# A change to a kernel

A Trainium2 kernel in raw Bass. Each change is traced through the code before it is run; then its result is given, and at the end why.

## The inputs

From the reference program:

~~~python
kernel_name = 'mk_adaln_d2_jaxref_r8_d8c63c'
~~~

The reference program's inputs, by name, type and shape:

~~~text
L0_attn_x: float32 [16, 256, 128]
L0_attn_Wattn: float32 [128, 384]
L0_attn_battn: float32 [384]
L0_attn_Wproj: float32 [128, 128]
L0_attn_bproj: float32 [128]
L0_attn_embk: float32 [128, 8]
L0_attn_embv: float32 [128, 8]
L0_ffn_gate_w: float32 [128, 8]
L0_ffn_c_fc: float32 [8, 128, 512]
L0_ffn_fc_bias: float32 [8, 1, 512]
L0_ffn_c_proj: float32 [8, 512, 128]
L0_ffn_proj_bias: float32 [8, 1, 128]
L0_c: float32 [16, 128]
L0_wmod: float32 [128, 768]
L1_attn_wq: float32 [128, 128]
L1_attn_bq: float32 [128]
L1_attn_wk: float32 [128, 128]
L1_attn_bk: float32 [128]
L1_attn_wv: float32 [128, 128]
L1_attn_bv: float32 [128]
L1_attn_wo: float32 [128, 128]
L1_attn_bo: float32 [128]
L1_attn_wi1: float32 [64, 128]
L1_attn_bi1: float32 [64]
L1_attn_wi2: float32 [1, 64]
L1_attn_bi2: float32 [1]
L1_ffn_Wr: float32 [128, 8]
L1_ffn_br: float32 [8]
L1_ffn_Wi: float32 [8, 128, 512]
L1_ffn_bi: float32 [8, 512]
L1_ffn_Wg: float32 [8, 128, 512]
L1_ffn_bg: float32 [8, 512]
L1_ffn_Wo: float32 [8, 512, 128]
L1_ffn_bo: float32 [8, 128]
L1_ffn_gamma: float32 [8, 128]
L1_ffn_beta: float32 [8, 128]
L1_c: float32 [16, 128]
L1_wmod: float32 [128, 768]
~~~

## The kernel

This version passes the check below. Parts that the changes do not touch are left out, as marked.

~~~python
from contextlib import ExitStack
import concourse.bass as bass
from concourse import mybir
ALU = mybir.AluOpType
ACT = mybir.ActivationFunctionType
AX = mybir.AxisListType
F32 = mybir.dt.float32
I32 = mybir.dt.int32
U32 = mybir.dt.uint32
BF16 = mybir.dt.bfloat16
P = 128
B, T, C, H = 16, 256, 128, 16
# ... lines 13 to 26 left out
def view(ap, offset, dims):
    return bass.AP(ap.tensor, ap.offset + offset, [list(ap.ap[0])] + dims)
def wait(eng, sem, value):
    if isinstance(value, int) and value <= 0:
        return
    eng.wait_ge(sem, value)
def phase_semaphore(nc, k, name):
# ... lines 34 to 48 left out
def norm_phase(nc, k, name, layer, beside, r, counted):
    with ExitStack() as ctx:
        def sb(n, s, dt=F32):
            return ctx.enter_context(nc.sbuf_tensor(n + name, s, dt))
        def sem(n):
            return phase_semaphore(nc, k, n + name)
# ... lines 55 to 58 left out
        ps_out = ctx.enter_context(nc.psum_tensor("ps_out" + name, [P, 2, CH], F32))
        ps_rows = ctx.enter_context(nc.psum_tensor("ps_rows" + name, [P, 3, CH], F32))
# ... lines 61 to 149 left out
        def _(act):
# ... lines 151 to 154 left out
            def normalise(c):
                act.wait_ge(shift_ready, c // 2 + 1)
                wait(act, back, c - 2)
                for j in range(4):
                    t = 4 * c + j
                    m = act.activation(normed[:, c % 3, j * P:(j + 1) * P], k.x[:, t, :], ACT.Identity,
                                       scale=rstd[:, t:t + 1], bias=shift[:, t:t + 1])
                m.then_inc(norm_act, 1)
            def modulate(c):
                act.wait_ge(back, c + 1)
                for s in range(CH // T):
                    b = c * (CH // T) + s
                    m = act.activation(k.hT[:, b * T:(b + 1) * T], ps_out[:, c % 2, s * T:(s + 1) * T], ACT.Identity,
                                       scale=k.mod[:, layer, 3, b:b + 1], bias=k.mod[:, layer, 2, b:b + 1])
                m.then_inc(h_ready, 1)
            def copy_rows(c):
                act.wait_ge(rows_turned, 2 * c + 1)
                act.activation(r.rows[:, 4 * c:4 * c + 2, :], ps_rows[:, 2 * c % 3, 0:2 * (C + E)].rearrange("p (j c) -> p j c", j=2),
                               ACT.Copy).then_inc(r.rows_act, 1)
# ... lines 174 to 211 left out
def open_phase(nc, d, k, a):
    with ExitStack() as ctx:
        def sb(n, s, dt=F32):
            return ctx.enter_context(nc.sbuf_tensor(n, s, dt))
        def sem(n):
            return phase_semaphore(nc, k, n)
# ... lines 218 to 233 left out
        ps_g = ctx.enter_context(nc.psum_tensor("ps_g0", [P, 2, CH], F32))
        ps_h = ctx.enter_context(nc.psum_tensor("ps_h0", [P, 2, CH], F32))
        ps_q = ctx.enter_context(nc.psum_tensor("ps_q0", [P, CH], F32))
        ps_k = ctx.enter_context(nc.psum_tensor("ps_k0", [P, CH], F32))
        ps_v = ctx.enter_context(nc.psum_tensor("ps_v0", [P, CH], F32))
        ps_m = ctx.enter_context(nc.psum_tensor("ps_m0", [P, CH], F32))
# ... lines 240 to 428 left out
        def _(act):
            def modulate(n):
# ... lines 431 to 433 left out
                for s in range(CH // T):
                    b = n * (CH // T) + s
                    m = act.activation(k.hT[:, b * T:(b + 1) * T], ps_h[:, n % 2, s * T:(s + 1) * T], ACT.Identity,
                                       scale=k.mod[:, 0, 1, b:b + 1], bias=k.mod[:, 0, 0, b:b + 1])
# ... lines 438 to 442 left out
            def normalise(n):
                act.wait_ge(shift_ready, n + 1)
                wait(act, back, n - 1)
                for j in range(4):
                    t = 4 * n + j
                    m = act.activation(normed[:, n % 2, j * P:(j + 1) * P], x_rows[:, t, :], ACT.Identity,
                                       scale=rstd[:, t:t + 1], bias=shift[:, t:t + 1])
# ... lines 450 to 454 left out
            act.activation(cond_exp[:, :, :], cond[:, :, :], ACT.Exp, scale=-1.0).then_inc(exp_ready, 1)
# ... lines 456 to 465 left out
            act.activation(flip_v[:, :], ps_v[:, P:P + HD], ACT.Copy).then_inc(flip_copied, 1)
# ... lines 467 to 555 left out
def rel_attention_phase(nc, k, a):
    with ExitStack() as ctx:
        def sb(n, s, dt=F32):
            return ctx.enter_context(nc.sbuf_tensor(n, s, dt))
        def sem(n):
            return phase_semaphore(nc, k, n)
# ... lines 562 to 570 left out
        gates, wproj = sb("gates0", [P, 2, 2, C]), sb("wproj_b0", [P, 2, C])
        stats = sb("stats_x0", [P, 2, 6])
        warm = sb("warm1", [P, 1])
        ps_s = ctx.enter_context(nc.psum_tensor("ps_s", [P, GROUPS, CH], F32))
        ps_t = ctx.enter_context(nc.psum_tensor("ps_t", [P, 2, CH], F32))
        ps_r = ctx.enter_context(nc.psum_tensor("ps_r", [P, CH], F32))
        ps_y = ctx.enter_context(nc.psum_tensor("ps_y", [P, 2, T], F32))
# ... lines 578 to 580 left out
        inv_copied, y_ready, projd, added = (sem(n) for n in ("inv_copied", "y_ready", "projd", "added"))
# ... lines 582 to 588 left out
        def exists(m):
            return 0 <= m < PAIRS
# ... lines 591 to 618 left out
        def _(sp):
            def gate_rows(b):
                wait(sp, wproj_ready, b - 1)
                wait(sp, x_biased, b - 1)
                sp.dma_start(gates[:, b % 2, :, :], bass.AP(k.gate_dram.tensor, 6 * C * b, [[0, P], [1, 2 * C]])).then_inc(gates_in[b % 2], 16)
# ... lines 624 to 634 left out
        def _(pool):
            def values(b):
                wait(pool, folded, 2 * (b - 1))
                for ch in range(2):
                    m = pool.tensor_copy(view(v_diag[:, b % 2, ch, 0, :], 0, [[16 * HD, 4], [5 * HD, 4], [1, HD]]),
                                         view(a.v[:, (2 * b + ch) * C:(2 * b + ch + 1) * C], 0, [[QUADRANT, 4], [HD, 4], [1, HD]]))
                m.then_inc(v_ready, 1)
# ... lines 642 to 648 left out
            def gate_weights(b):
                pool.wait_ge(gates_in[b % 2], 16 * (b // 2 + 1))
                wait(pool, projd, b - 1)
                pool.tensor_tensor(wproj[:, b % 2, :], a.wproj[:, :], gates[:, b % 2, 0, :], ALU.mult).then_inc(wproj_ready, 1)
                xs = k.x[:, 2 * b:2 * b + 2, :]
                pool.tensor_tensor(xs, xs, view(gates[:, b % 2, 1, :], 0, [[0, 2], [1, C]]), ALU.add).then_inc(x_biased, 1)
# ... lines 655 to 661 left out
            values(0)
            for m in range(STEPS):
# ... lines 664 to 675 left out
                elif j == 2:
                    if 1 <= b < B:
                        values(b)
# ... lines 679 to 681 left out
        def _(pe):
# ... lines 683 to 709 left out
            def turn(m, part):
# ... lines 711 to 713 left out
                for u in range(part * half, min(n, half + part * half)):
# ... lines 715 to 734 left out
            def values(b, half):
                pe.wait_ge(copied, copies(NP * b + 2 * half + 2))
                pe.wait_ge(v_ready, b + 1)
                if half == 0:
                    wait(pe, added, b)
                for h in range(4):
                    for ch in range(half + 1):
                        for p in range(GROUPS):
                            pe.matmul(ps_y[rows(p), 0, P * half:P * (half + 1)], v_diag[:, b % 2, ch, 4 * p + h, :],
                                      view(probT[:, half + ch, p, 0, :], TB * h, [[QUADRANT, 16], [1, TB]]),
                                      start=half == 0 and h == 0, stop=False, skip_group_check=True)
            def denominators(b):
                pe.wait_ge(inv_spread, b + 1)
                for p in range(GROUPS):
                    x = pe.matmul(ps_y[rows(p), 1, :], a.head_rows[:, :, :], inv_diag[:, p, :, :],
                                  start=False, stop=True, skip_group_check=True)
                x.then_inc(inv_turned, 1)
# ... lines 752 to 766 left out
            for m in range(STEPS):
# ... lines 768 to 780 left out
                elif j == 1:
                    if tail:
                        values(b - 1, 0)
# ... lines 784 to 787 left out
                elif j == 2:
# ... lines 789 to 794 left out
                    if tail:
                        values(b - 1, 1)
                else:
                    if exists(m - 1):
                        turn(m - 1, 0)
                    if tail:
                        denominators(b - 1)
# ... lines 802 to 809 left out
        def _(dve):
# ... lines 811 to 831 left out
            def add(b):
                dve.wait_ge(projd, b + 1)
                dve.wait_ge(x_biased, b + 1)
                xs = k.x[:, 2 * b:2 * b + 2, :]
                dve.tensor_tensor(xs, ps_y[:, 0, :].rearrange("p (u c) -> p u c", u=2), xs, ALU.add).then_inc(added, 1)
            def statistics(b):
                dve.wait_ge(added, b + 1)
# ... lines 839 to 865 left out
        def _(act):
# ... lines 867 to 870 left out
            def copy(m):
                j, t = m % NP, turns(m)
                for unit in units(m):
                    act.wait_ge(turned, t + 1)
                    for row, to, n, ch, s in unit:
                        act.activation(probT[to:to + n, store(m, ch), :, (2 * j + s) % 4, :],
                                       ps_t[row:row + n, t % 2, :].rearrange("p (g c) -> p g c", g=GROUPS),
                                       ACT.Copy).then_inc(copied, 1)
                    t += 1
            def copy_rel(m):
                act.wait_ge(rel_done, m + 1)
                wait(act, rel_masked, m - 2)
                act.activation(rel_raw[:, m % 3, :], ps_r[:, 0:T], ACT.Copy).then_inc(rel_copied, 1)
            act.activation(warm[:, :], k.eps[:, 0:1], ACT.Exp)
            for m in range(STEPS):
# ... lines 886 to 888 left out
                if exists(m - 1):
                    copy(m - 1)
# ... lines 891 to 901 left out
        sp.dma_start(a.w_rows[:, i, :], d["L1_attn_" + name]).then_inc(a.w_in, 16)
    sp.dma_start(a.wi1_rows[:, :], d["L1_attn_wi1"]).then_inc(a.w_in, 16)
    sp.dma_start(a.bq[:, :], column("L1_attn_bq", P), allow_slow_non_contiguous=True).then_inc(a.w_in, 16)
    sp.dma_start(a.bi1[:, :], column("L1_attn_bi1", C // 2), allow_slow_non_contiguous=True).then_inc(a.w_in, 16)
    sp.dma_start(a.wi2[:, :], d["L1_attn_wi2"].rearrange("o p -> p o"), allow_slow_non_contiguous=True).then_inc(a.w_in, 16)
    sp.dma_start(a.bi2[:, :], bass.AP(d["L1_attn_bi2"].tensor, 0, [[0, P], [1, 1]]),
                 allow_slow_non_contiguous=True).then_inc(a.w_in, 16)
    for i, name in enumerate(("bk", "bv")):
        sp.dma_start(a.bkv[:, i * C:(i + 1) * C],
                     bass.AP(d["L1_attn_" + name].tensor, 0, [[0, P], [1, C]])).then_inc(a.w_in, 16)
    sp.wait_ge(a.w_in, 16 * 11)
TINY = 2.0 ** -126
def middle_phase(nc, k, r, a):
    with ExitStack() as ctx:
        def sb(n, s, dt=F32):
            return ctx.enter_context(nc.sbuf_tensor(n, s, dt))
        def sem(n):
            return phase_semaphore(nc, k, n)
        w_T = sb("w_T1", [P, 3 * C])
        wi1_T = sb("wi1_T", [P, C // 2])
# ... lines 922 to 928 stand in the diff
        std, rstd, shift = sb("std1", [P, NT]), sb("rstd1", [P, NT]), sb("shift1", [P, NT])
        normed = sb("normed1", [P, 2, CH])
        hT = sb("hT1", [P, 2, CH])
        hid = sb("hid1", [C // 2, 2, CH])
        imp_row = sb("imp_row", [P, NTOK])
        imp_col = sb("imp_col", [P, NT])
        compared = sb("compared", [P, 4, T])
        ps_out = ctx.enter_context(nc.psum_tensor("ps_out1", [P, CH], F32))
        ps_q = ctx.enter_context(nc.psum_tensor("ps_q1", [P, CH], F32))
# ... lines 938 to 943 stand in the diff
        rstd_ready, shift_ready, norm_done = sem("rstd_ready_m"), sem("shift_ready_m"), sem("norm_done_m")
        back, h_ready, const_ready = sem("back_m"), sem("h_ready_m"), sem("const_ready_m")
        w_turned, w_copied, wi2_ready, pool_step = sem("w_turned1"), sem("w_copied1"), sem("wi2_ready"), sem("pool_step_m")
        q_ready, kv_ready, hid_ready, imp_ready = sem("q_ready1"), sem("kv_ready1"), sem("hid_ready1"), sem("imp_ready1")
        q_copied, kv_copied, hid_copied, imp_copied = sem("q_copied1"), sem("kv_copied1"), sem("hid_copied1"), sem("imp_copied1")
        col_turned, col_ready, ranked, bq_ready = sem("col_turned"), sem("col_ready"), sem("ranked"), sem("bq_ready")
        block = ctx.enter_context(nc.Block())
        STEPS = NCH + 5
        def chunk(n):
            return 0 <= n < NCH
        @block.sync
        def _(sp):
            for n in range(LEAD, NCH):
                choice_rows(sp, k, r, n)
# ... lines 958 to 975 stand in the diff
            step(pool.memset(a.head_mask[:, :], 1.0))
            for p in range(4):
                m = a.head_mask[4 * HD * p:4 * HD * (p + 1), :]
                step(pool.affine_select(out=m, in_=m, compare_op=ALU.is_ge, fill=0.0, base=0,
                                        pattern=[[-HD, 4]], channel_multiplier=1))
                step(pool.affine_select(out=m, in_=m, compare_op=ALU.is_ge, fill=0.0, base=HD - 1,
                                        pattern=[[HD, 4]], channel_multiplier=-1))
# ... lines 983 to 989 stand in the diff
                pe.wait_ge(norm_done, n + 1)
                wait(pe, h_ready, n)
                for j in range(4):
                    m = pe.transpose(ps_out[:, j * P:(j + 1) * P], normed[:, n % 2, j * P:(j + 1) * P], k.ident[:, :])
                m.then_inc(back, 1)
            def hidden(n):
                pe.wait_ge(h_ready, n + 1)
                wait(pe, imp_copied, n)
                pe.matmul(ps_i[0:C // 2, :], wi1_T[:, :], hT[:, n % 2, :], start=True, stop=True).then_inc(hid_ready, 1)
            def queries(n):
                wait(pe, q_copied, n)
                pe.matmul(ps_q[:, :], w_T[:, 0:C], hT[:, n % 2, :], start=True, stop=True).then_inc(q_ready, 1)
            def keys_values(n, g):
                wait(pe, kv_copied, 2 * n + g)
                for j in range(2):
                    m = pe.matmul(ps_kv[:, j * 2 * C:(j + 1) * 2 * C], hT[:, n % 2, (2 * g + j) * P:(2 * g + j + 1) * P],
                                  w_T[:, C:3 * C], start=True, stop=True)
                m.then_inc(kv_ready, 1)
            def importance(n):
                pe.wait_ge(hid_copied, n + 1)
# ... lines 1010 to 1016 left out
                m.then_inc(col_turned, 1)
            for i in range(4):
                pe.transpose(ps_q[:, i * C:(i + 1) * C], a.w_rows[:, i, :], k.ident[:, :])
            pe.transpose(ps_kv[:, 0:C // 2], a.wi1_rows[:, :], k.ident[0:C // 2, 0:C // 2]).then_inc(w_turned, 1)
            for i in range(STEPS):
                if i == 3:
                    pe.wait_ge(w_copied, 3)
                    pe.wait_ge(wi2_ready, 1)
                if chunk(i - 3):
                    hidden(i - 3)
                    queries(i - 3)
                if chunk(i - 2):
                    to_columns(i - 2)
                if chunk(i - 4):
                    columns(i - 4)
                if chunk(i - 3):
                    keys_values(i - 3, 0)
                    importance(i - 3)
                if chunk(i - 3):
                    keys_values(i - 3, 1)
        @block.scalar
# ... lines 1038 to 1047 stand in the diff
                               bias=k.eps[:, 0:1]).then_inc(std_ready, 1)
            def normalize(n):
                act.wait_ge(shift_ready, n + 1)
                wait(act, back, n - 1)
                for j in range(4):
                    t = 4 * n + j
                    m = act.activation(normed[:, n % 2, j * P:(j + 1) * P], k.x[:, t, :], ACT.Identity,
                                       scale=rstd[:, t:t + 1], bias=shift[:, t:t + 1])
                m.then_inc(norm_done, 1)
            def modulate(n):
                act.wait_ge(back, n + 1)
                wait(act, kv_ready, 2 * (n - 1))
                for s in range(CH // T):
                    b = n * (CH // T) + s
                    m = act.activation(hT[:, n % 2, s * T:(s + 1) * T], ps_out[:, s * T:(s + 1) * T], ACT.Identity,
                                       scale=k.mod[:, 1, 1, b:b + 1], bias=k.mod[:, 1, 0, b:b + 1])
                m.then_inc(h_ready, 1)
            def rectify(n):
                act.wait_ge(hid_ready, n + 1)
                wait(act, imp_ready, n - 1)
                act.activation(hid[:, n % 2, :], ps_i[0:C // 2, :], ACT.Relu, bias=a.bi1[:, 0:1]).then_inc(hid_copied, 1)
            def queries(n):
                act.wait_ge(q_ready, n + 1)
                act.activation(a.qT[:, n * CH:(n + 1) * CH], ps_q[:, :], ACT.Identity, scale=QK_SCALE,
# ... lines 1072 to 1074 left out
                act.activation(imp_row[:, n * CH:(n + 1) * CH], ps_i[:, :], ACT.Identity, bias=a.bi2[:, 0:1]).then_inc(imp_copied, 1)
            act.wait_ge(w_turned, 1)
            act.activation(w_T[:, :], ps_q[:, 0:3 * C], ACT.Copy).then_inc(w_copied, 1)
            act.activation(a.wo_T[:, :], ps_q[:, 3 * C:4 * C], ACT.Copy).then_inc(w_copied, 1)
            act.activation(wi1_T[:, :], ps_kv[:, 0:C // 2], ACT.Copy).then_inc(w_copied, 1)
            weigh(0)
            weigh(1)
            act.wait_ge(bq_ready, 1)
            for i in range(STEPS):
                if chunk(i - 3):
                    rectify(i - 3)
                    queries(i - 3)
                if chunk(i - 2):
                    modulate(i - 2)
                if chunk(i + 2):
                    weigh(i + 2)
                if chunk(i - 3):
                    importance(i - 3)
                if chunk(i - 1):
                    deviation(i - 1)
                    normalize(i - 1)
# ... lines 1096 to 1101 stand in the diff
                for j in range(4):
                    m = dve.bn_stats(stats[:, j, :], k.x[:, 4 * n + j, :])
                m.then_inc(stats_ready, 1)
                dve.wait_ge(stats_ready, n + 1)
                dve.nop(nofuse=True)
                for j in range(4):
                    m = dve.bn_aggr(moments[:, 4 * n + j, :], stats[:, j, :])
                m.then_inc(var_ready, 1)
            def weigh(n):
                wait(dve, added, n - 1)
                for j in range(4):
# ... lines 1113 to 1119 stand in the diff
                dve.reciprocal(rstd[:, c], std[:, c]).then_inc(rstd_ready, 1)
                dve.wait_ge(rstd_ready, n + 1)
                dve.scalar_tensor_tensor(out=shift[:, c], in0=moments[:, c, 0], scalar=-1.0, in1=rstd[:, c],
                                         op0=ALU.mult, op1=ALU.mult).then_inc(shift_ready, 1)
            def keys_values(n, g):
                u = 2 * n + g
                dve.wait_ge(kv_ready, u + 1)
                dve.tensor_tensor(a.kv[:, 2 * u:2 * u + 2, :], ps_kv[:, :].rearrange("p (j c) -> p j c", j=2),
                                  view(a.bkv[:, :], 0, [[0, 2], [1, 2 * C]]), ALU.add).then_inc(kv_copied, 1)
            def rank(n):
                dve.wait_ge(col_turned, n + 1)
                if n == 0:
                    dve.wait_ge(const_ready, 1)
                dve.tensor_copy(imp_col[:, 4 * n:4 * n + 4], ps_col[:, 0:4]).then_inc(col_ready, 1)
                dve.wait_ge(col_ready, n + 1)
                wait(dve, ranked, n)
                dve.nop(nofuse=True)
                for j in range(4):
                    t = 4 * n + j
                    m = dve.scalar_tensor_tensor(out=compared[:, j, :], in0=imp_row[:, t // 2 * T:(t // 2 + 1) * T],
                                                 scalar=imp_col[:, t:t + 1], in1=before[:, t % 2, :],
# ... lines 1141 to 1159 left out
FLAT = 4 * KEPT
CHUNKS = -(-FLAT // P)
# ... lines 1162 to 1173 left out
def sparse_attention_phase(nc, k, a):
    with ExitStack() as ctx:
        def sb(n, s, dt=F32):
            return ctx.enter_context(nc.sbuf_tensor(n, s, dt))
        def sem(n):
            return phase_semaphore(nc, k, n)
# ... lines 1180 to 1183 left out
        v_flat = sb("v_flat1", [P, 3, CHUNKS, 4, 4 * HD])
# ... lines 1185 to 1187 left out
        probT = sb("probT1", [P, 2, CHUNKS, 4, T])
# ... lines 1189 to 1191 left out
        gates, wo = sb("gates1", [P, B, 2, C]), sb("wo_b1", [P, 2, C])
        ps_s = ctx.enter_context(nc.psum_tensor("ps_s1", [P, 4, CH], F32))
        ps_t = ctx.enter_context(nc.psum_tensor("ps_t1", [P, 2, CH], F32))
        ps_y = ctx.enter_context(nc.psum_tensor("ps_y1", [P, 2, T], F32))
        ps_g = ctx.enter_context(nc.psum_tensor("ps_g1", [P, CH], F32))
# ... lines 1197 to 1200 left out
        added, biased = sem("added1"), sem("biased1")
# ... lines 1202 to 1209 left out
        def exists(m):
            return 0 <= m < ROUNDS
# ... lines 1212 to 1214 left out
        def _(sp):
            sp.dma_start(gates[:, :, :, :].rearrange("p b i c -> p b (i c)"),
# ... lines 1217 to 1225 left out
        def _(pe):
            def gather(b):
# ... lines 1228 to 1230 left out
                wait(pe, added, b - 3)
# ... lines 1232 to 1246 left out
            def turn(m, parts):
                pe.wait_ge(expd, m + 1)
                for c in parts:
                    t = CHUNKS * m + c
# ... lines 1251 to 1255 left out
            def values(b, parts):
                pe.wait_ge(copied, 2 * CHUNKS * (b + 1))
                pe.wait_ge(v_in[b % 2], 16 * len(pieces) * (b // 2 + 1))
                wait(pe, y_ready, b)
                for c in parts:
                    for p in range(4):
                        pe.matmul(ps_y[group(p), 0, :], v_flat[:, b % 3, c, p, :], probT[:, b % 2, c, p, :],
                                  start=c == 0, stop=c == CHUNKS - 1, skip_group_check=True)
            def denominators(b):
                pe.wait_ge(inv_spread, b + 1)
                for u in range(2):
                    x = pe.transpose(ps_y[:, 1, u * P:(u + 1) * P], inv_wide[:, b % 2, u, :, :], k.ident[:, :])
                x.then_inc(y_done, 1)
            def project(b):
                pe.wait_ge(y_ready, b + 1)
                pe.wait_ge(wo_ready, b + 1)
                pe.wait_ge(k_copied, min(b + 4, B))
                pe.wait_ge(v_ready, min(b + 4, B))
                for u in range(2):
                    x = pe.matmul(ps_g[:, out_at + u * P:out_at + (u + 1) * P], y_T[:, b % 2, u * P:(u + 1) * P], wo[:, b % 2, :],
                                  start=True, stop=True, skip_group_check=True)
                x.then_inc(projd, 1)
            gather(0)
            for m in range(ROUNDS + 4):
# ... lines 1280 to 1285 stand in the diff
                    turn(m - 1, (0, 1))
                if u == 0 and b + 1 < B:
                    gather(b + 1)
                if u == 1 and 1 <= b <= B:
# ... lines 1290 to 1298 stand in the diff
                s = view(ps_s[:, 0, :], 0, [[CH, 4], [KEPT, 4], [1, KEPT]])
                dve.wait_ge(score, m + 1)
                dve.tensor_reduce(neg_max[:, m % 2, :, :], s, AX.X, ALU.max, negate=True).then_inc(maxed, 1)
                dve.wait_ge(maxed, m + 1)
                wait(dve, turned, CHUNKS * (m - 1))
                wait(dve, half_done, m - 1)
                dve.tensor_tensor(prob[:, m % 2, :, :, :], s, view(neg_max[:, m % 2, :, :], 0, [[4, 4], [1, 4], [0, KEPT]]),
                                  ALU.add).then_inc(subbed, 1)
            def row_sums(m):
                dve.wait_ge(quarter_done, m + 1)
                dve.tensor_reduce(row_sum[:, m // 2 % 2, m % 2, :], quartered[:, m % 2, :, :], AX.X, ALU.add).then_inc(summed, 1)
            def invert(b):
                dve.wait_ge(summed, 2 * (b + 1))
                dve.reciprocal(row_inv[:, b % 2, :, :], row_sum[:, b % 2, :, :]).then_inc(inv_ready, 1)
            def normalize(b):
                dve.wait_ge(inv_copied, b + 1)
                dve.tensor_tensor(y_T[:, b % 2, :], ps_y[:, 0, :], inv_y[:, :], ALU.mult).then_inc(y_ready, 1)
            def add(b):
                dve.wait_ge(projd, b + 1)
                dve.wait_ge(biased, b + 1)
                xs = k.x[:, 2 * b:2 * b + 2, :]
                dve.tensor_tensor(xs, ps_g[:, out_at:out_at + 2 * P].rearrange("p (u c) -> p u c", u=2), xs, ALU.add).then_inc(added, 1)
            for m in range(ROUNDS + 4):
                b, u = m // 2, m % 2
                if exists(m):
                    shift(m)
                if u == 0 and b >= 2:
                    normalize(b - 2)
                if u == 1 and b >= 2:
                    add(b - 2)
                if exists(m - 1):
                    row_sums(m - 1)
                if u == 0 and 1 <= b <= B:
                    invert(b - 1)
        @block.scalar
        def _(act):
            def split_values(b):
                act.wait_ge(gathered, b + 1)
                if b >= 2:
                    act.wait_ge(k_ready, b - 1)
                act.activation(k_rows[:, b % 2, :], ps_g[:, k_at:k_at + KEPT], ACT.Copy).then_inc(k_copied, 1)
                if b >= 2:
                    act.wait_ge(v_in[b % 2], 16 * len(pieces) * (b // 2))
                act.activation(v_rows[:, b % 2, :], ps_g[0:KEPT, v_at:v_at + C], ACT.Copy).then_inc(v_ready, 1)
            def exp(m):
# ... lines 1344 to 1352 stand in the diff
                                   ps_t[0:n, t % 2, :].rearrange("p (g q) -> p g q", g=4), ACT.Copy).then_inc(copied, 1)
            def copy_inv(b):
                act.wait_ge(y_done, b + 1)
                act.activation(inv_y[:, :], ps_y[:, 1, :], ACT.Copy).then_inc(inv_copied, 1)
            split_values(0)
            act.wait_ge(probs_clear, 1)
            for m in range(ROUNDS + 4):
                b, u = m // 2, m % 2
# ... lines 1361 to 1371 stand in the diff
                wait(pool, gathered, b - 1)
                for ch in range(2):
                    m = pool.tensor_scalar(select[:, b % 2, ch, :], a.places[:, :], a.rank[:, 2 * b + ch:2 * b + ch + 1], None,
                                           ALU.is_equal)
                m.then_inc(selected, 1)
            def spread(b):
                pool.wait_ge(k_copied, b + 1)
                wait(pool, score, 2 * (b - 1))
                pool.tensor_tensor(k_diag[:, b % 2, :, :], view(k_rows[:, b % 2, :], 0, [[0, 4], [1, KEPT]]),
                                   view(a.head_mask[:, :], 0, [[1, 4], [0, KEPT]]), ALU.mult).then_inc(k_ready, 1)
            def part_sums(m):
                pool.wait_ge(expd, m + 1)
                rows = prob[:, m % 2, :, :, :].rearrange("p g h r -> p (g h) r")
                wait(pool, quarter_done, m - 1)
                pool.tensor_tensor(halved[:, m % 2, :, :], rows[:, :, 0:HALF], rows[:, :, HALF:KEPT], ALU.add).then_inc(half_done, 1)
                pool.wait_ge(half_done, m + 1)
                wait(pool, summed, m - 1)
                pool.tensor_tensor(quartered[:, m % 2, :, :], halved[:, m % 2, :, 0:QUARTER], halved[:, m % 2, :, QUARTER:HALF],
                                   ALU.add).then_inc(quarter_done, 1)
            def widen(b):
                pool.wait_ge(inv_ready, b + 1)
# ... lines 1393 to 1395 left out
            def gate_weights(b):
# ... lines 1397 to 1399 left out
                pool.tensor_tensor(wo[:, b % 2, :], a.wo_T[:, :], gates[:, b, 0, :], ALU.mult).then_inc(wo_ready, 1)
                xs = k.x[:, 2 * b:2 * b + 2, :]
                pool.tensor_tensor(xs, xs, view(gates[:, b, 1, :], 0, [[0, 2], [1, C]]), ALU.add).then_inc(biased, 1)
# ... lines 1403 to 1406 left out
            pool.memset(probT[:, :, CHUNKS - 1, :, :], 0.0).then_inc(probs_clear, 1)
# ... lines 1408 to 1433 left out
KT = TOPK * NT
# ... lines 1435 to 1476 left out
def route_phase(nc, k, r, name, biased, capacity, weights):
    with ExitStack() as ctx:
        def sb(n, s, dt=F32):
            return ctx.enter_context(nc.sbuf_tensor(n + name, s, dt))
        def sem(n):
            return phase_semaphore(nc, k, n + name)
# ... lines 1483 to 1504 left out
        part_f = sb("part_f", [P, 2, KT])
# ... lines 1506 to 1511 left out
        ps = ctx.enter_context(nc.psum_tensor("ps_route" + name, [P, 3, CH], F32))
# ... lines 1513 to 1546 left out
        def _(act):
            act.wait_ge(gap_ready, 1)
            act.activation(gap[:, :], gap[:, :], ACT.Exp).then_inc(exp_ready, 1)
            for n in range(KT):
# ... lines 1551 to 1553 left out
                act.activation(column_hit[:, n % (2 * GROUP), :], column_eq[:, n // GROUP % 2, n % GROUP, :], ACT.Copy,
                               scale=choice_id[:, n:n + 1]).then_inc(column_ready, 1)
            act.wait_ge(placed, KT)
            act.activation(owner_T[:, :], ps[0:SC, 2, 0:P], ACT.Copy).then_inc(owner_copied, 1)
        @block.vector
        def _(dve):
# ... lines 1560 to 1588 left out
            step(dve.reciprocal(r.weight[:, 0:NT], best[:, :]))
            step(dve.tensor_tensor(r.weight[:, NT:KT], r.weight[:, 0:NT], gap[:, :], ALU.mult))
# ... lines 1591 to 1620 left out
            step(dve.tensor_copy(part_f[:, :, :], part_i[:, :, :]))
            for g in range(KT // GROUP):
                wait(dve, column_ready, GROUP * (g - 1))
                dve.tensor_tensor(column_eq[:, g % 2, :, :], view(column[:, :], 0, [[0, GROUP], [1, SC]]),
                                  view(part_f[:, 0, :], GROUP * g, [[1, GROUP], [0, SC]]), ALU.is_equal).then_inc(eq_ready, 1)
                wait(dve, placed, GROUP * (g - 1))
                dve.tensor_tensor(lane_hit[:, g % 2, :, :], view(lane[:, :], 0, [[0, GROUP], [1, P]]),
                                  view(part_f[:, 1, :], GROUP * g, [[1, GROUP], [0, P]]), ALU.is_equal).then_inc(lane_ready, 1)
# ... lines 1629 to 1637 left out
            if capacity is not None:
                step(dve.scalar_tensor_tensor(out=r.weight[:, :], in0=keep[:, :], scalar=float(capacity), in1=r.weight[:, :],
# ... lines 1640 to 1653 left out
def choice_rows(sp, k, r, n):
    for c in range(TOPK):
        first = c * NT + 4 * n
        sp.dma_start(r.got[:, c, 4 * n:4 * n + 4, :],
                     k.y_dram.rearrange("(n p) c -> p n c", p=P)[:, first:first + 4, :]).then_inc(r.rows_in[n], 16)
def expert_phase(nc, k, r, name, weights, gated, ahead):
# ... lines 1660 to 1663 left out
    with ExitStack() as ctx:
        def sb(n, s, dt=F32):
            return ctx.enter_context(nc.sbuf_tensor(n + name, s, dt))
        def sem(n):
            return phase_semaphore(nc, k, n + name)
# ... lines 1669 to 1675 left out
        act2 = sb("act2", [P, 2, FK, XS]) if gated else None
        y = sb("y", [P, UNROLL, 2, C])
        ps_x = ctx.enter_context(nc.psum_tensor("ps_x" + name, [P, CH], F32))
        ps_h = ctx.enter_context(nc.psum_tensor("ps_h" + name, [P, nf, 2, 2, XS], F32))
        ps_o = ctx.enter_context(nc.psum_tensor("ps_o" + name, [P, 2, CH], F32))
        if gated:
# ... lines 1682 to 1696 left out
        def exists(j):
            return 0 <= j < XTILES
# ... lines 1699 to 1703 left out
        def _(sp):
            if gated:
# ... lines 1706 to 1718 left out
            sp.dma_start(r.gates[:, :, :], bass.AP(k.gate_dram.tensor, r.gates_at, [[0, P], [6 * C, B], [1, C]])).then_inc(r.gates_in, 16)
# ... lines 1720 to 1724 left out
        def _(pe):
# ... lines 1726 to 1746 left out
            def second_layer(j):
                s = j % UNROLL
                pe.wait_ge(g_ready if gated else act_ready, 2 * j + 2)
                wait(pe, out_read if gated else y_ready, j - 1)
# ... lines 1751 to 1763 left out
        def _(act):
            def copy_weights(n):
# ... lines 1766 to 1769 left out
                act.activation(fc[:, s, :, :].rearrange("p l f -> p (l f)"), r.fc[:, bass.ds(e, 1), :, :].rearrange("p o l f -> p (o l f)"), ACT.Copy)
                act.activation(fc_bias[:, s, :], fc_biases[:, bass.ds(e, 1), :, :].rearrange("p o l f -> p (o l f)"), ACT.Copy)
                act.activation(proj[:, s, :, :].rearrange("p f c -> p (f c)"), r.proj[:, bass.ds(e, 1), :, :].rearrange("p o f c -> p (o f c)"),
                               ACT.Copy).then_inc(w_copied, 1)
            if resident:
                act.wait_ge(r.weights_in, 16 * E * (nf + 1))
                act.wait_ge(tables_in, 16 * (nf * FK + nr))
                if gated:
# ... lines 1778 to 1780 left out
            for n in range(-1, XTILES + 1):
                if exists(n):
# ... lines 1783 to 1785 left out
                    for g in range(2):
                        for l in range(nf):
# ... lines 1788 to 1790 left out
                            for f in (2 * g, 2 * g + 1):
                                m = act.activation(out[:, slot % 2, f, 0:w], ps_h[:, l, g, f % 2, 0:w],
                                                   ACT.Tanh if l else ACT.Gelu, scale=0.5 if l else 1.0,
# ... lines 1794 to 1796 left out
                if exists(n):
                    act.wait_ge(x_turned, n + 1)
                    wait(act, fc_ready, 2 * nf * (n - 1))
                    act.activation(x_T[:, n % 2, 0:P * halves(n)], ps_x[:, 0:P * halves(n)], ACT.Copy).then_inc(x_copied, 1)
# ... lines 1801 to 1803 left out
        def _(dve):
            dve.wait_ge(tables_in, 16 * (nf * FK + nr))
            if gated:
                dve.tensor_scalar(fc_biases[:, :, 1, :], fc_biases[:, :, 1, :], 0.5, None, ALU.mult).then_inc(halved, 1)
            def gate(n, g):
                slot, w = n % 2, P * halves(n)
                dve.wait_ge(act_ready, 4 * n + 2 * g + 2)
                a1 = act1[:, slot, 2 * g:2 * g + 2, 0:w]
                dve.scalar_tensor_tensor(out=a1, in0=act2[:, slot, 2 * g:2 * g + 2, 0:w], scalar=1.0, in1=a1,
                                         op0=ALU.add, op1=ALU.mult).then_inc(g_ready, 1)
# ... lines 1814 to 1861 left out
            for j in range(-1, XTILES + 1):
                if gated:
                    if exists(j):
                        held[j] = rows(j)
                    if exists(j + 1):
                        gate(j + 1, 0)
                    if exists(j):
                        residual(j, held[j][0])
                    if exists(j + 1):
                        gate(j + 1, 1)
# ... lines 1872 to 1876 left out
        def _(pool):
            if gated:
# ... lines 1879 to 1895 left out
                gather(j)
            for j in range(XTILES + 1):
                if not gated and exists(j - 1):
                    scatter(j - 1)
                if gated and exists(j):
                    pool.wait_ge(var_ready, j + 1)
                    pool.tensor_tensor(inv_std[:, j % 2, 0:halves(j)], moments[:, j % 2, 0:halves(j), 1], exponent[:, 0:halves(j)], ALU.pow).then_inc(inv_ready, 1)
                if exists(j + ROWS):
                    if gated:
                        pool.wait_ge(out_read, j + 1)
                        pool.nop(nofuse=True)
                    elif j == 0:
                        pool.wait_ge(x_turned, j + 1)
                        pool.nop(nofuse=True)
                    gather(j + ROWS)
                if gated and exists(j - 1):
                    scatter(j - 1)
def final_phase(nc, d, k, r):
    with ExitStack() as ctx:
        def sb(n, s, dt=F32):
            return ctx.enter_context(nc.sbuf_tensor(n, s, dt))
# ... lines 1917 to 1923 stand in the diff
        block = ctx.enter_context(nc.Block())
        def chunk(n):
            return 0 <= n < NCH
        @block.scalar
        def _(act):
            for n in range(NCH):
                act.wait_ge(rows_in[n], 16 * TOPK)
                wait(act, both_ready, 4 * (n - 2))
                for j in range(4):
                    t = 4 * n + j
                    act.activation(part[:, n % 3, j, :], got[:, 0, t, :], ACT.Copy, scale=r.weight[:, t:t + 1]).then_inc(part_ready, 1)
        @block.vector
        def _(dve):
            def weigh(n):
                wait(dve, added, n - 2)
                for j in range(4):
                    t = 4 * n + j
                    dve.wait_ge(part_ready, t + 1)
                    dve.scalar_tensor_tensor(out=both[:, n % 3, j, :], in0=got[:, 1, t, :], scalar=r.weight[:, NT + t:NT + t + 1],
                                             in1=part[:, n % 3, j, :], op0=ALU.mult, op1=ALU.add).then_inc(both_ready, 1)
            def add(n):
                dve.wait_ge(gated, n + 1)
                xs = k.x[:, 4 * n:4 * n + 4, :]
                dve.tensor_tensor(xs, xs, both[:, n % 3, :, :], ALU.add).then_inc(added, 1)
            for i in range(NCH + 1):
                if chunk(i):
                    weigh(i)
                if chunk(i - 1):
                    add(i - 1)
        @block.gpsimd
        def _(pool):
            pool.wait_ge(gates_in, 16)
            for n in range(NCH):
                pool.wait_ge(both_ready, 4 * (n + 1))
                y = view(both[:, n % 3, 0, :], 0, [[2 * C, 2], [C, 2], [1, C]])
                pool.tensor_tensor(y, y, view(gates[:, 2 * n, :], 0, [[C, 2], [0, 2], [1, C]]), ALU.mult).then_inc(gated, 1)
        @block.sync
        def _(sp):
            for n in range(LEAD, NCH):
                choice_rows(sp, k, r, n)
            out = d["out"].rearrange("(n p) c -> p n c", p=P)
            for n in range(NCH):
                sp.wait_ge(added, n + 1)
                sp.dma_start(out[:, 4 * n:4 * n + 4, :], k.x[:, 4 * n:4 * n + 4, :]).then_inc(stored, 16)
            sp.wait_ge(stored, 16 * NCH)
def experts(nc, d, k, name, layer, gate_w, gate_b, capacity, weights, gated, ahead, then):
    with ExitStack() as ctx:
        def sb(n, s, dt=F32):
            return ctx.enter_context(nc.sbuf_tensor(n + name, s, dt))
        r = Place()
        r.weight, r.expert = sb("weight", [P, KT]), sb("expert", [P, XTILES], I32)
# ... lines 1975 to 1991 left out
        r.got = sb("got", [P, TOPK, NT, C])
        r.gates, r.gates_in, r.gates_at = sb("gates", [P, B, C]), phase_semaphore(nc, k, "gates_in_" + name), (3 * layer + 2) * C
        r.rows_in = [phase_semaphore(nc, k, f"rows_in{n}_" + name) for n in range(NCH)]
        expert_phase(nc, k, r, "_x" + name, weights, gated, ahead)
# ... lines 1996 to 2004 left out
        def sb(n, s, dt=F32):
            return ctx.enter_context(nc.sbuf_tensor(n, s, dt))
# ... lines 2007 to 2038 left out
        def sb(n, s, dt=F32):
            return ctx.enter_context(nc.sbuf_tensor(n, s, dt))
# ... lines 2041 to 2054 left out
        def sb(n, s, dt=F32):
            return ctx.enter_context(nc.sbuf_tensor(n, s, dt))
# ... lines 2057 to 2104 left out
~~~

## The check

Each version is built for the chip and then run in the instruction-level simulator with its race detector on. The run must end, and the outputs must be finite and agree with the reference within bounds. A version can fail by a data race, a semaphore race, a deadlock, NaN or inf, wrong values, a read of memory that it has not written, or a refusal by the build. The simulator fills memory that was never written with NaN and refuses most reads of bytes that still belong to an earlier tile.

## Change 1, to the kernel above

~~~diff
--- before.py
+++ after.py
@@ -922,7 +922,6 @@
         wi2_rep = sb("wi2_rep", [C // 2, P])
         before = sb("before", [P, 2, T])
         got, rows_in = r.got, r.rows_in
-        part = sb("part", [P, 3, 4, C])
         both = sb("both", [P, 2, 4, C])
         stats = sb("stats1", [P, 4, 6])
         moments = k.moments
@@ -938,6 +937,7 @@
         ps_kv = ctx.enter_context(nc.psum_tensor("ps_kv1", [P, CH], F32))
         ps_i = ctx.enter_context(nc.psum_tensor("ps_i1", [P, CH], F32))
         ps_col = ctx.enter_context(nc.psum_tensor("ps_col1", [P, CH], F32))
+        part = ctx.enter_context(nc.psum_tensor("ps_part1", [P, 2, 4, C], F32))
         part_ready, both_ready, gated, added = sem("part_ready"), sem("both_ready"), sem("gated_m"), sem("added0")
         gates, gates_in = r.gates, r.gates_in
         stats_ready, var_ready, std_ready = sem("stats_ready_m"), sem("var_ready_m"), sem("std_ready_m")
@@ -958,18 +958,13 @@
         @block.gpsimd
         def _(pool):
             step = Chain(pool, pool_step)
-            def add(n):
+            def gate(n):
                 pool.wait_ge(both_ready, 4 * (n + 1))
                 if n == 0:
                     pool.wait_ge(gates_in, 16)
-                y = both[:, n % 2, :, :]
-                pool.tensor_tensor(view(both[:, n % 2, 0, :], 0, [[2 * C, 2], [C, 2], [1, C]]),
-                                   view(both[:, n % 2, 0, :], 0, [[2 * C, 2], [C, 2], [1, C]]),
-                                   view(gates[:, 2 * n, :], 0, [[C, 2], [0, 2], [1, C]]), ALU.mult).then_inc(gated, 1)
-                pool.wait_ge(gated, n + 1)
-                xs = k.x[:, 4 * n:4 * n + 4, :]
-                pool.tensor_tensor(xs, xs, y, ALU.add).then_inc(added, 1)
-            add(0)
+                y = view(both[:, n % 2, 0, :], 0, [[2 * C, 2], [C, 2], [1, C]])
+                pool.tensor_tensor(y, y, view(gates[:, 2 * n, :], 0, [[C, 2], [0, 2], [1, C]]), ALU.mult).then_inc(gated, 1)
+            gate(0)
             step(pool.memset(before[:, :, :], -TINY))
             step(pool.affine_select(out=before[:, :, :], in_=before[:, :, :], compare_op=ALU.is_gt, fill=0.0, base=0,
                                     pattern=[[P, 2], [-1, T]], channel_multiplier=1))
@@ -983,7 +978,7 @@
             pool.iota(a.places[:, :], [[1, KEPT]], base=0, channel_multiplier=0,
                       allow_small_or_imprecise_dtypes=True).then_inc(const_ready, 1)
             for n in range(1, NCH):
-                add(n)
+                gate(n)
         @block.tensor
         def _(pe):
             def to_columns(n):
@@ -1038,10 +1033,10 @@
         def _(act):
             def weigh(n):
                 act.wait_ge(rows_in[n], 16 * TOPK)
-                wait(act, both_ready, 4 * (n - 2))
+                wait(act, both_ready, 4 * (n - 1))
                 for j in range(4):
                     t = 4 * n + j
-                    act.activation(part[:, n % 3, j, :], got[:, 0, t, :], ACT.Copy, scale=r.weight[:, t:t + 1]).then_inc(part_ready, 1)
+                    act.activation(part[:, n % 2, j, :], got[:, 0, t, :], ACT.Copy, scale=r.weight[:, t:t + 1]).then_inc(part_ready, 1)
             def deviation(n):
                 act.wait_ge(var_ready, n + 1)
                 act.activation(std[:, 4 * n:4 * n + 4], moments[:, 4 * n:4 * n + 4, 1], ACT.Sqrt,
@@ -1096,6 +1091,9 @@
         @block.vector
         def _(dve):
             def statistics(n):
+                dve.wait_ge(gated, n + 1)
+                xs = k.x[:, 4 * n:4 * n + 4, :]
+                dve.tensor_tensor(xs, xs, both[:, n % 2, :, :], ALU.add).then_inc(added, 1)
                 dve.wait_ge(added, n + 1)
                 wait(dve, var_ready, n)
                 dve.nop(nofuse=True)
@@ -1113,7 +1111,7 @@
                     t = 4 * n + j
                     dve.wait_ge(part_ready, t + 1)
                     dve.scalar_tensor_tensor(out=both[:, n % 2, j, :], in0=got[:, 1, t, :], scalar=r.weight[:, NT + t:NT + t + 1],
-                                             in1=part[:, n % 3, j, :], op0=ALU.mult, op1=ALU.add).then_inc(both_ready, 1)
+                                             in1=part[:, n % 2, j, :], op0=ALU.mult, op1=ALU.add).then_inc(both_ready, 1)
             def invert(n):
                 c = slice(4 * n, 4 * n + 4)
                 dve.wait_ge(std_ready, n + 1)
@@ -1280,6 +1278,9 @@
                 b, u = m // 2, m % 2
                 if exists(m):
                     scores(m)
+                if u == 0 and b >= 2:
+                    values(b - 2, (2,))
+                    denominators(b - 2)
                 if u == 1 and b >= 2:
                     project(b - 2)
                 if exists(m - 1):
@@ -1290,9 +1291,6 @@
                     values(b - 1, (0, 1))
                 if exists(m - 1):
                     turn(m - 1, (2,))
-                if u == 1 and 1 <= b <= B:
-                    values(b - 1, (2,))
-                    denominators(b - 1)
         @block.vector
         def _(dve):
             def shift(m):
@@ -1344,9 +1342,9 @@
                 act.wait_ge(subbed, m + 1)
                 p_ = prob[:, m % 2, :, :, :]
                 act.activation(p_, p_, ACT.Exp).then_inc(expd, 1)
-            def copy(m):
+            def copy(m, parts):
                 b, u = m // 2, m % 2
-                for c in range(CHUNKS):
+                for c in parts:
                     t, n = CHUNKS * m + c, flat_rows(c)
                     act.wait_ge(turned, t + 1)
                     act.activation(probT[0:n, b % 2, c, :, u * P:(u + 1) * P],
@@ -1361,11 +1359,13 @@
                 if u == 0 and b >= 2:
                     copy_inv(b - 2)
                 if exists(m - 1):
-                    copy(m - 1)
+                    copy(m - 1, (0, 1))
+                if u == 0 and b + 1 < B:
+                    split_values(b + 1)
+                if exists(m - 1):
+                    copy(m - 1, (2,))
                 if exists(m):
                     exp(m)
-                if u == 0 and b + 1 < B:
-                    split_values(b + 1)
         @block.gpsimd
         def _(pool):
             def choose(b):
@@ -1917,7 +1917,7 @@
         def sem(n):
             return phase_semaphore(nc, k, n)
         got, rows_in = r.got, r.rows_in
-        part = sb("part_f", [P, 3, 4, C])
+        part = ctx.enter_context(nc.psum_tensor("ps_part_f", [P, 3, 4, C], F32))
         both = sb("both_f", [P, 3, 4, C])
         part_ready, both_ready, gated, added = sem("part_ready_f"), sem("both_ready_f"), sem("gated_f"), sem("added_f")
         gates, gates_in, stored = r.gates, r.gates_in, sem("stored_f")
~~~

### Trace

1. The hunks, in order.
   - Middle phase: `part` leaves SBUF `[P,3,4,C]`. It becomes PSUM `ps_part1` `[P,2,4,C]` F32.
   - Pool: `add(n)` becomes `gate(n)`, which only multiplies `both` in place and increments `gated`.
   - ACT `weigh`: slot `n % 2`, wait `both_ready` at `4 * (n - 1)`.
   - DVE `statistics`: gains the wait on `gated`, the add into `k.x`, and the `added` increment.
   - DVE `weigh`: reads slot `n % 2`.
   - Sparse PE: `values(b,(2,))` and `denominators(b)` move from the end of round 2b+3 to round 2b+4, after `scores`.
   - Sparse ACT: `copy` is split by parts, with `split_values(b+1)` between part (0,1) and part (2), ahead of `exp`.
   - Final phase: `part` becomes PSUM `ps_part_f` `[P,3,4,C]`.

2. PSUM space. One middle slot is 4·128·4 = 2048 bytes, exactly one bank, so two slots take 2 banks. `ps_out`, `ps_q`, `ps_kv`, `ps_i` and `ps_col` are 512 fp32 each, so 5 banks. Total 7 of 8. The final phase shows 3 banks. Both fit on the printed lines.

3. Operand legality. ACT writes fp32 to PSUM, a 4-byte dtype. The DVE `scalar_tensor_tensor` takes `in0=got` from SBUF and `in1=part` from PSUM, a single PSUM tensor input. The scalar is an SBUF `[P,1]`. No GpSimd line names `part`; Pool's `gate` touches only `both` and `gates`. All legal.

4. Does the shorter ring of `part` overwrite live data? n=0 and n=1 wait on nothing. n=2 waits `both_ready` ≥ 4, so DVE `weigh(0)` has finished with slot 0. n=5 waits for 16, so `weigh(3)` has finished with slot 1. n=7 waits for 24, the end of `weigh(5)`. Bytes are never overwritten early.

5. Is the bank itself safe? ACT runs, for j in 0..3, `act.activation(part[:, n % 2, j, :], ...).then_inc(part_ready, 1)` with no wait between the j's. DVE runs `dve.wait_ge(part_ready, t + 1)` and then reads `part[:, n % 2, j, :]`. For n=0, the j=0 write completes and `part_ready` becomes 1. ACT goes on to bytes 512–1023 of the slot. DVE, released by value 1, reads bytes 0–511 of it. Both lie in the same 2 KiB bank, on all four quadrants. Nothing orders ACT's write of j=1 against DVE's read of j=0. Under the Trainium skill's page on PSUM, two different engines on one bank and quadrant at once collide even at disjoint columns, a ScalarE write against a VectorE read included, and the chip does not arbitrate.

6. Could another wait keep the two apart? `both_ready` at 4(n-1) orders ACT's chunk n only after DVE's chunk n-2. Within chunk 0 only `part_ready` links them, and it goes one way and one j at a time. A DVE that arrives late, after value 4(n+1), would miss the overlap, but at n=0 no line forces that. At n=0 DVE has little before it: `wait(dve, added, -1)` is no wait. In n=7 the `part_ready` counts are 29 to 32. In SBUF the disjoint 512-byte pieces were safe; the bank is what makes them conflict.

7. The final phase has the same form. Slot `n % 3` is one bank, ACT writes j=1 after incrementing `part_ready` for j=0, and DVE waits only `t + 1`. The bank is exposed there too.

8. The moved add. Pool gates `both` after `both_ready` 4(n+1), and DVE waits `gated` n+1 before reading it. `dve.wait_ge(added, n + 1)` stands between the add and `bn_stats`, so the same-engine read-after-write is covered. DVE `weigh(n)` waits `added` n-1, so `both` slot n-2 has been read. Can this deadlock? `weigh(n)` must follow `statistics(n-2)` on the DVE queue. The DVE loop is left out, so its order stays open.

9. ACT in the same phase. At i=0, `weigh(2)` needs 4, which DVE `weigh(0)` supplies from ACT's prologue. At i=3, `weigh(5)` needs 16, the end of DVE `weigh(3)`, whose `part` was issued at ACT i=1. No cycle shows in the printed lines.

10. Sparse PE. Batch 0: `values(0,(0,1))` at m=3, chunk 2 and `denominators(0)` at m=4. Batch 15: m=33, then m=34, inside `ROUNDS + 4` = 36. The accumulation in `ps_y` stays open in between. Could anything clear its bits? The next `start` in `ps_y[:, 0, :]` is `values(1,(0,1))` at m=5, after `y_ready` reaches 1. No other matmul targets that bank.

11. Is `probT` reuse safe? Batch 2 is turned from m=5 on, behind `values(0,(2,))` at m=4. Matmuls complete in program order, so `turned` for batch 2 implies those reads have ended. For `v_flat`, batch 3 reuses slot 0, and `gather(3)` at m=4 follows `values(0,(2,))`; `split_values(3)` waits for `gathered`, then gives `v_ready`. The SP waits are left out.

12. Does the new ACT order jam? At m=4 PE issues scores, values and denominators, turn (0,1), gather(3), turn (2). ACT does `copy_inv(0)`, copy (0,1), `split_values(3)`, copy (2), `exp(4)`. The orders match. `exp(4)` already depended on `gather(3)` through turn (2), so the move adds no dependence on Pool's `choose`. For `ps_g`, `project` waits `k_copied` and `v_ready` at min(b+4, B), and that keeps its bank apart from the ACT reads.

13. Weighing. The sparse moves, the ring length, the space and the operands close on printed lines. The remaining fault is the unordered ACT write and DVE read in one bank of `ps_part1`, met in the middle phase at n=0, j=1 against j=0, and repeated in `ps_part_f`. On a chip the harm depends on overlap, which pipelining by single j invites. Expected first failure: a PSUM bank conflict reported as a data race. The doubt is whether an ACT write and a DVE read at disjoint columns are caught.

Verdict before the run: it fails with a data race (chance of passing: 32 in 100).

### Result

The version failed with a data race.

~~~text
PsumBankConflict: PSUM bank conflict (core 0): DVE READ(ps_part1) and the earlier Activation WRITE(ps_part1) both use PSUM bank 5, partitions 0-31, and nothing orders them: the earlier instruction is Activation instruction #807 and engine DVE is only synchronized with Activation instructions through #804.
Prior Instruction I-14871 : ACT Activation out=[dt.float32@ps_part1_set+384:[[1024, 128], [1, 128]]] in=[dt.float32@got_m0_set+384:[[8192, 128], [1, 128]], 0, dt.float32@weight_m0_set+3:[[64, 128], [1, 1]], 0] func=ActivationFunctionType.Copy  update:S[part_ready]++1
Current Instruction I-15066 : DVE TensorScalarPtr wait:S[part_ready]>=1 out=[dt.float32@both_set:[[1024, 128], [1, 128]]] in=[dt.float32@got_m0_set+4096:[[8192, 128], [1, 128]], dt.float32@weight_m0_set+32:[[64, 128], [1, 1]], dt.float32@ps_part1_set:[[1024, 128], [1, 128]]] op0=AluOpType.mult reverse0=False op1=AluOpType.add reverse1=False apply_transpose=False is_tensor_scalar_addr=False is_scalar_tensor_tensor=True is_tensor_tensor_scan=False negate_second_output=False  update:S[both_ready]++1
~~~

## Trying a fix

Step 5 found it. The message shows ACT #807, the j=3 write at ps_part1+384, unordered with DVE's j=0 read; part_ready>=1 covers only #804. DVE must wait for the chunk's four increments, in the final phase too, which also keeps part in PSUM.

~~~diff
--- before.py
+++ after.py
@@ -1108,7 +1108,7 @@
             def weigh(n):
                 wait(dve, added, n - 1)
+                dve.wait_ge(part_ready, 4 * (n + 1))
                 for j in range(4):
                     t = 4 * n + j
-                    dve.wait_ge(part_ready, t + 1)
                     dve.scalar_tensor_tensor(out=both[:, n % 2, j, :], in0=got[:, 1, t, :], scalar=r.weight[:, NT + t:NT + t + 1],
                                              in1=part[:, n % 2, j, :], op0=ALU.mult, op1=ALU.add).then_inc(both_ready, 1)
@@ -1937,7 +1937,7 @@
             def weigh(n):
                 wait(dve, added, n - 2)
+                dve.wait_ge(part_ready, 4 * (n + 1))
                 for j in range(4):
                     t = 4 * n + j
-                    dve.wait_ge(part_ready, t + 1)
                     dve.scalar_tensor_tensor(out=both[:, n % 3, j, :], in0=got[:, 1, t, :], scalar=r.weight[:, NT + t:NT + t + 1],
                                              in1=part[:, n % 3, j, :], op0=ALU.mult, op1=ALU.add).then_inc(both_ready, 1)
~~~

Count 4(n+1) puts all four ACT writes of a slot before DVE's first read. The existing both_ready waits put the previous reads of that slot before its next writes, and other slots use other banks. ACT's four `weigh` writes never wait for DVE's same chunk, so the new wait makes no cycle. What remains is a hidden fault: the DVE loop is left out, and weigh(n) placed ahead of statistics(n-2) would now deadlock; omitted sparse waits are a smaller risk. Chance of passing: 82 in 100.

The patched version passed the check.

The run confirms both hunks together: no race was left, and no deadlock showed, so the risk that the forecast saw in the left-out DVE loop did not come true. The patched version was not run on a chip. The patch cures the fault and keeps `part` in PSUM. It gives up DVE's work on a chunk's first pieces while ACT still writes its later ones. The final-phase hunk was not tested alone.

## Why change 1 failed

The deciding rule is the message's and the Trainium skill's page on PSUM: two engines on one bank and quadrant need ordering even at disjoint columns. In the passing kernel the same waits sufficed because `part` was in SBUF, where disjoint pieces do not conflict.

If the two accesses overlap on a chip, DVE can read wrong values: that page gives `PSUM_COLLISION`, status 1004, wrong reads and mostly dropped writes for colliding accesses, though it says a write colliding only with a read landed intact.

The trace in hindsight. The trace's forecast was right, and step 5 decided it; it paired the j=1 write with the j=0 read, and the message names a later write of the same chunk, the same hole.
Step 10 is false in "No other matmul targets that bank": `ps_y` `[P, 2, T]` is 2·256·4 = 2048 bytes, one bank, and `denominators` transposes into `ps_y[:, 1, ...]`. It is issued after chunk 2 closes the sum, so the order still holds.
Step 6's "DVE has little before it" and step 8's open order rested on the left-out DVE loop; the patched version ran to its end, so that order does not deadlock.
The result settles the closing doubt: an ACT write and a DVE read at disjoint columns are caught. Step 7's second fault, in `ps_part_f`, was not reached by the failing run; the patched version does not have it. That pass leaves no simulator failure from the sparse moves.

To carry over. When a buffer shared by two engines moves from SBUF to PSUM, recheck each per-piece semaphore handshake by bank and quadrant: every write there must be ordered against every read by the other engine, whichever of the two comes first. Here the reader waits for all four writes of a slot, and the writer's return wait covers all its reads. A strict alternation of write and read, with a wait each way per piece, would also order them.
